# A change to a kernel

A Trainium2 kernel in raw Bass. Each change is traced through the code before it is run; then its result is given, and at the end why.

## The inputs

From the reference program:

~~~python
kernel_name = 'mk_adj_resnorm_d1_adj_r2_406f9f'
_drawn_inputs = setup_inputs
def setup_inputs(seed: int=0):
    np.random.seed(seed)
    _w = jnp.asarray
    def _rec_inputs():
        import jax
        import jax.numpy as jnp
        _gk = jax.random.key(seed)
        x = -0.0001538 + 1 * jax.random.normal(jax.random.fold_in(_gk, 1), (32, 256, 384), jnp.float32)
        _a = jax.random.bernoulli(jax.random.fold_in(_gk, 2), 0.0078125, (32, 256, 256))
        _af = _a.astype(jnp.float32)
        _af = _af * jax.random.uniform(jax.random.fold_in(_gk, 3), (32, 256, 256), jnp.float32, 0.05, 0.999992)
        adj = _af
        return (x, adj)
    x, adj = _rec_inputs()
    def _L0_gnn_setup():
        import jax, jax.numpy as jnp
        import numpy as np
        B, N, D, H = (8, 512, 384, 12)
        HD = D // H
        def _split_heads(x):
            b, n, _ = x.shape
            return x.reshape(b, n, H, HD).transpose(0, 2, 1, 3)
        key = jax.random.key(seed)
        ks = jax.random.split(key, 10)
        input_graph = jax.random.normal(ks[0], (B, N, D), dtype=jnp.float32)
        u = jax.random.uniform(ks[1], (B, N, N), dtype=jnp.float32)
        keep = jax.random.uniform(ks[2], (B, N, N)) < 0.15
        adj = jnp.where(keep, u, 0.0)
        s = 1.0 / np.sqrt(D)
        Wq = jax.random.normal(ks[3], (D, D), dtype=jnp.float32) * s
        bq = jnp.zeros((D,), dtype=jnp.float32)
        Wk = jax.random.normal(ks[4], (D, D), dtype=jnp.float32) * s
        bk = jnp.zeros((D,), dtype=jnp.float32)
        Wv = jax.random.normal(ks[5], (D, D), dtype=jnp.float32) * s
        bv = jnp.zeros((D,), dtype=jnp.float32)
        beta = jnp.asarray(0.1, dtype=jnp.float32)
        return {'input_graph': input_graph, 'adj': adj, 'Wq': Wq, 'bq': bq, 'Wk': Wk, 'bk': bk, 'Wv': Wv, 'bv': bv, 'beta': beta}
    _L0_gnn_all = _L0_gnn_setup()
    _L0_gnn_in = {k: v for k, v in _L0_gnn_all.items() if k in ('Wq', 'bq', 'Wk', 'bk', 'Wv', 'bv', 'beta')}
    del _L0_gnn_all
    return {'x': x, 'adj': adj, 'L0_gnn_Wq': _L0_gnn_in['Wq'], 'L0_gnn_bq': _L0_gnn_in['bq'], 'L0_gnn_Wk': _L0_gnn_in['Wk'], 'L0_gnn_bk': _L0_gnn_in['bk'], 'L0_gnn_Wv': _L0_gnn_in['Wv'], 'L0_gnn_bv': _L0_gnn_in['bv'], 'L0_gnn_beta': _L0_gnn_in['beta']}
def setup_inputs(seed=0):
    import zlib
    import numpy as np
    out = dict(_drawn_inputs(seed))
    spreads = {'L0_gnn_bq': (0.0, 0.322), 'L0_gnn_bk': (0.0, 0.8), 'L0_gnn_bv': (0.0, 0.1)}
    factors = {}
    for name, (base, spread) in spreads.items():
        noise = np.random.default_rng([zlib.crc32(name.encode()), seed]).standard_normal(out[name].shape)
        drawn = base * np.exp(spread * noise) if base else spread * noise
        out[name] = jnp.asarray(drawn.astype(out[name].dtype))
    for name, factor in factors.items():
        out[name] = (out[name] * factor).astype(out[name].dtype)
    return out
~~~

## The kernel

This version passes the check below.

~~~python
from contextlib import ExitStack
import concourse.bass as bass
from concourse import mybir
F32 = mybir.dt.float32
F32R = mybir.dt.float32r
I32 = mybir.dt.int32
ALU = mybir.AluOpType
ACT = mybir.ActivationFunctionType
P = 128
MASKED = -9.0e15
BIG = 3.0e38
EPS = 1e-5
RSQRT_SEED = 0x5F3759DF
NEWTON = 3
DMA = 16
def graph_attention_program(nc, x, adj, wq, bq, wk, bk, wv, bv, beta, out):
    B, N, D = x.shape
    HD = 32
    H = D // HD
    T = N // P
    C = D // P
    G = D // P
    J = P // HD
    NH = 4
    NX = 6
    XB = 5
    HV = 8
    NJ = 4
    NP = 8
    CHAIN = 4 * NEWTON + 2
    scale = float(HD) ** -0.5
    def by_blocks(n, h):
        return n < B - 1 and h % 3 != 2
    def jobs_of(n, h):
        if n < B - 1:
            jobs = {
                0: (("O", 1, n - 2),),
                1: (("X", 0, n + 2), ("K", 0, n + 1)),
                2: (("G", 1, n - 2), ("Q", 0, n + 1)),
                3: (("K", 1, n + 1),),
                4: (("O", 2, n - 2),),
                5: (("V", 0, n + 1),),
                6: (("G", 2, n - 2), ("Q", 1, n + 1)),
                7: (("X", 1, n + 2), ("Q", 2, n + 1)),
                8: (("O", 0, n - 1),),
                9: (("X", 2, n + 2), ("K", 2, n + 1)),
                10: (("G", 0, n - 1),),
                11: (("V", 1, n + 1),),
            }
        else:
            jobs = {
                0: (("O", 1, n - 2),),
                1: (("O", 2, n - 2),),
                2: (("G", 1, n - 2),),
                3: (("G", 2, n - 2),),
                5: (("O", 0, n),),
                7: (("G", 0, n),),
                8: (("O", 0, n - 1),),
                9: (("O", 1, n - 1),),
                10: (("G", 0, n - 1), ("G", 1, n - 1)),
                11: (("O", 2, n - 1), ("O", 1, n)),
            }
        turn = () if by_blocks(n, h) else (("T", h, n),)
        return turn + tuple(job for job in jobs.get(h, ()) if 0 <= job[2] < B)
    first_jobs = tuple(("X", c, 0) for c in range(C))
    first_jobs += tuple(("Q", g, 0) for g in range(G)) + (("K", 0, 0),)
    second_jobs = tuple(("K", g, 0) for g in range(1, G))
    second_jobs += tuple(("V", t, 0) for t in range(T)) + tuple(("X", c, 1) for c in range(C))
    last_jobs = (("G", 2, B - 2), ("G", 1, B - 1), ("O", 2, B - 1), ("G", 2, B - 1))
    ring = [*first_jobs, *second_jobs, *(job for n in range(B) for h in range(H) for job in jobs_of(n, h)), *last_jobs]
    place = {job: r for r, job in enumerate(ring)}
    turned_before = [0]
    for step in range(B * H):
        turned_before.append(turned_before[-1] + (not by_blocks(step // H, step % H)))
    heads_slot = {job[1:]: i % 2 for i, job in enumerate([job for job in ring if job[0] == "O"])}
    def on_act(job):
        return job[0] in "QVXO" or (job[0] == "T" and (job[2] < B - 1 or job[1] % 2 == 1))
    def on_dve(job):
        return job[0] in "KXG" or (job[0] == "T" and not on_act(job))
    act_taken, dve_taken = [0], [0]
    for job in ring:
        act_taken.append(act_taken[-1] + on_act(job))
        dve_taken.append(dve_taken[-1] + on_dve(job))
    x_v = x.rearrange("b (t p) d -> b p t d", p=P)
    adj_v = adj.rearrange("b (t p) k -> b p t k", p=P)
    out_v = out.rearrange("b (t p) d -> b p t d", p=P)
    ctx = ExitStack()
    with ctx:
        def sb(name, shape, dt=F32):
            return ctx.enter_context(nc.sbuf_tensor(name, shape, dt))
        def sem(name):
            return ctx.enter_context(nc.semaphore(name))
        blocks = sb("blocks", [P, 2, 2 * J, HV, T, HD])
        w_raw = blocks[:, 1, :, :, :, :].rearrange("p k h t q -> p (k h t q)")[:, 0:3 * C * D].rearrange(
            "p (n c d) -> p n c d", n=3, c=C)
        w_high = sb("w_high", [P, 3, C, D], F32R)
        w_low = sb("w_low", [P, 3, C, D], F32R)
        qk_bias = sb("qk_bias", [P, 2, G])
        bv_row = sb("bv_row", [P, D])
        beta_col = sb("beta_col", [P, 1])
        ident = sb("ident", [P, P])
        x_sb = sb("x_sb", [P, XB, T, D])
        adj_sb = sb("adj_sb", [P, 2, T, N])
        adj_beta = sb("adj_beta", [P, T, N])
        bias_sb = sb("bias_sb", [P, 2, T, N])
        xt_high = sb("xt_high", [P, 2, C, N], F32R)
        xt_low = sb("xt_low", [P, 2, C, N], F32R)
        qk = sb("qk", [P, 2, 2, G, N])
        v_sb = sb("v_sb", [P, 3, T, D])
        neg_scores = sb("neg_scores", [P, T * NH, N])
        neg_max = sb("neg_max", [P, 2, T, H])
        probs = sb("probs", [P, T * NX, N])
        row_sum = sb("row_sum", [P, 2, T, H])
        inv_sum = sb("inv_sum", [P, 2, T, H])
        probs_t = sb("probs_t", [P, NP, T, N])
        shuffled = sb("shuffled", [P, 2, T, J, HV, T, HD])
        heads_t = sb("heads_t", [P, 2, N])
        att = sb("att", [P, 2, T, D])
        y_sb = sb("y_sb", [P, T, D])
        stats = sb("stats", [P, T, 6])
        mean_var = sb("mean_var", [P, T, 2])
        var_eps = sb("var_eps", [P, T])
        half_bits = sb("half_bits", [P, T], I32)
        rstd = sb("rstd", [P, T])
        nt_a = sb("nt_a", [P, T])
        nt_b = sb("nt_b", [P, T])
        nt_c = sb("nt_c", [P, T])
        shift = sb("shift", [P, T])
        last_stats = sb("last_stats", [P, 2 * T, 6])
        last_mean_var = sb("last_mean_var", [P, 2 * T, 2])
        last_half = sb("last_half", [P, 2 * T], I32)
        last_var, last_rstd, last_a, last_b, last_shift = (
            sb(f"last_{name}", [P, 2 * T]) for name in ("var", "rstd", "a", "b", "shift"))
        o_sb = sb("o_sb", [P, 2, T, D])
        def bank(name):
            return ctx.enter_context(nc.psum_tensor(name, [P, 512], F32))
        s_bank = [bank(f"s_bank{j}") for j in range(J)]
        j_bank = [bank(f"j_bank{n}") for n in range(NJ)]
        w_in = [sem(f"w_in{n}") for n in range(3)]
        qk_bias_in = sem("qk_bias_in")
        small_in = sem("small_in")
        x_in = [sem(f"x_in{n}") for n in range(XB)]
        adj_in = [sem(f"adj_in{n}") for n in range(2)]
        out_done = [sem(f"out_done{n}") for n in range(2)]
        ident_zero = sem("ident_zero")
        ident_ready = sem("ident_ready")
        bias_scaled = sem("bias_scaled")
        w_high_ready = sem("w_high_ready")
        w_low_ready = sem("w_low_ready")
        job_ready = sem("job_ready")
        taken_a = sem("taken_a")
        taken_v = sem("taken_v")
        scores_ready = sem("scores_ready")
        max_ready = sem("max_ready")
        exp_ready = sem("exp_ready")
        blocks_ready = sem("blocks_ready")
        shuffled_in = [sem(f"shuffled_in{n}") for n in range(2)]
        inv_ready = sem("inv_ready")
        not_edge_ready = sem("not_edge_ready")
        adj_beta_ready = sem("adj_beta_ready")
        bias_ready = sem("bias_ready")
        res_ready = sem("res_ready")
        y_ready = sem("y_ready")
        stats_ready = sem("stats_ready")
        moments_ready = sem("moments_ready")
        var_ready = sem("var_ready")
        half_ready = sem("half_ready")
        chain = sem("chain")
        normed = sem("normed")
        last_chain = sem("last_chain")
        last_shift_ready = sem("last_shift_ready")
        last_normed_v = sem("last_normed_v")
        last_normed_a = sem("last_normed_a")
        passed_v, passed_p = sem("passed_v"), sem("passed_p")
        def wait(eng, s, value):
            if value > 0:
                eng.wait_ge(s, value)
        def wait_taken(eng, r):
            wait(eng, taken_a, act_taken[r + 1])
            wait(eng, taken_v, dve_taken[r + 1])
        def wait_job(eng, job):
            eng.wait_ge(job_ready, place[job] + 1)
        def place_of(n, h):
            if n == B - 1 and h < HV:
                half = shuffled[:, n % 2, :, :, :, :, :].rearrange("p k a h t q -> p (k a h t q)")
                return (half[:, h * T * N:(h + 1) * T * N].rearrange("p (k q) -> p k q", k=T), ("O", 2, n - 2))
            i = J * n + (h // 3 if n < B - 1 else h - HV)
            before = i - NP
            return (probs_t[:, i % NP, :, :], ("O", (3 * (before % J) + 2) // J, before // J) if before >= 0 else None)
        def wait_probs_free(eng, s):
            if s >= NX:
                before = s - NX
                if by_blocks(before // H, before % H):
                    wait(eng, blocks_ready, before + 1 - turned_before[before])
                else:
                    wait_job(eng, ("T", before % H, before // H))
        block = ctx.enter_context(nc.Block())
        @block.sync
        def _(sp):
            def load_w(n):
                sp.dma_start(w_raw[:, n, :, :], (wq, wk, wv)[n].rearrange("(c p) n -> p c n", p=P)).then_inc(w_in[n], DMA)
            def load_x(n):
                wait(sp, y_ready, n - XB + 1)
                sp.dma_start(x_sb[:, n % XB, :, :], x_v[n]).then_inc(x_in[n % XB], DMA)
            def load_adj(n):
                wait(sp, bias_ready, n - 1)
                sp.dma_start(adj_sb[:, n % 2, :, :], adj_v[n]).then_inc(adj_in[n % 2], DMA)
            def shuffle(n):
                sp.wait_ge(blocks_ready, HV * (n + 1))
                if n >= 2:
                    wait_job(sp, ("O", 2, n - 2))
                for c in range(J):
                    for a in range(J):
                        src = blocks[HD * a:HD * (a + 1), n % 2, c:2 * J:J, :, :, :]
                        sp.dma_start(shuffled[HD * c:HD * (c + 1), n % 2, :, a, :, :, :], src).then_inc(shuffled_in[n % 2], DMA)
            def store(n):
                sp.wait_ge(normed, T * (n + 1))
                sp.dma_start(out_v[n], o_sb[:, n % 2, :, :]).then_inc(out_done[n % 2], DMA)
            load_x(0)
            load_w(0)
            load_w(1)
            load_adj(0)
            load_w(2)
            load_x(1)
            load_adj(1)
            load_x(2)
            load_x(3)
            load_adj(2)
            for n in range(B - 1):
                shuffle(n)
                if n + 3 < B:
                    load_adj(n + 3)
                if n >= 3:
                    store(n - 3)
                if n + 4 < B:
                    load_x(n + 4)
            store(B - 4)
            store(B - 3)
            for i, n in ((0, B - 2), (1, B - 1)):
                sp.wait_ge(last_normed_v, i + 1)
                sp.dma_start(out_v[n, :, 0, :], o_sb[:, n % 2, 0, :]).then_inc(out_done[n % 2], DMA)
                sp.wait_ge(last_normed_a, i + 1)
                sp.dma_start(out_v[n, :, 1, :], o_sb[:, n % 2, 1, :]).then_inc(out_done[n % 2], DMA)
            for n in range(2):
                sp.wait_ge(out_done[n], DMA * (B // 2 - 1 + T))
        @block.tensor
        def _(pe):
            def project(kind, a, n, b):
                if a == 0 and kind in "QKV" and n == 0:
                    pe.wait_ge(w_high_ready, 1 + "QKV".index(kind))
                wait(pe, taken_v, dve_taken[place["X", C - 1, n] + 1])
                q = "QKV".index(kind)
                m = 0
                for wp, xp in ((w_high, xt_high), (w_high, xt_low), (w_low, xt_high)):
                    if wp is w_low and n == 0:
                        pe.wait_ge(w_low_ready, 1 + q)
                    for c in range(C):
                        if kind == "V":
                            mm = pe.matmul(b[:, 0:D], xp[:, n % 2, c, a * P:(a + 1) * P], wp[:, q, c, :],
                                           start=(m == 0), stop=(m == 3 * C - 1))
                        else:
                            mm = pe.matmul(b[:, 0:N], wp[:, q, c, a * P:(a + 1) * P], xp[:, n % 2, c, :],
                                           start=(m == 0), stop=(m == 3 * C - 1))
                        m += 1
                return mm
            def turn_x(c, n, b):
                if c == 0:
                    pe.wait_ge(x_in[n % XB], (n // XB + 1) * DMA)
                for t in range(T):
                    mm = pe.transpose(b[:, t * P:(t + 1) * P], x_sb[:, n % XB, t, c * P:(c + 1) * P], ident[:, :])
                return mm
            def values(g, n, b):
                if n < B - 1:
                    pe.wait_ge(shuffled_in[n % 2], (n // 2 + 1) * J * J * DMA)
                wait_taken(pe, max(place["T", h, n] for h in range(J * g, J * (g + 1)) if not by_blocks(n, h)))
                wait(pe, taken_a, act_taken[place["V", T - 1, n] + 1])
                for k in range(T):
                    for j in range(J):
                        h = J * g + j
                        if by_blocks(n, h):
                            probs_k = shuffled[:, n % 2, k, :, h - h // 3, :, :]
                        else:
                            probs_k = place_of(n, h)[0][:, k, :]
                            if n < B - 1:
                                probs_k = probs_k.rearrange("p (t a q) -> p a t q", t=T, a=J)
                        mm = pe.matmul(b[HD * j:HD * (j + 1), 0:N], v_sb[:, n % 3, k, h * HD:(h + 1) * HD],
                                       probs_k, start=(k == 0), stop=(k == T - 1))
                return mm
            def turn_heads(g, n, b):
                wait(pe, taken_a, act_taken[place["O", g, n] + 1])
                for t in range(T):
                    mm = pe.transpose(b[:, t * P:(t + 1) * P], heads_t[:, heads_slot[g, n], t * P:(t + 1) * P], ident[:, :])
                return mm
            def turn(h, n, b):
                s = H * n + h
                pe.wait_ge(exp_ready, T * (s + 1))
                for t in range(T):
                    for k in range(T):
                        mm = pe.transpose(b[:, k * N + t * P:k * N + (t + 1) * P],
                                          probs[:, (T * s + t) % (T * NX), k * P:(k + 1) * P], ident[:, :])
                return mm
            def run(job):
                kind, a, n = job
                r = place[job]
                b = j_bank[r % NJ]
                if r >= NJ:
                    wait_taken(pe, r - NJ)
                if kind == "T":
                    mm = turn(a, n, b)
                elif kind == "X":
                    mm = turn_x(a, n, b)
                elif kind == "O":
                    mm = values(a, n, b)
                elif kind == "G":
                    mm = turn_heads(a, n, b)
                else:
                    mm = project(kind, a, n, b)
                mm.then_inc(job_ready, 1)
            def scores(n, g):
                wait_taken(pe, place["K", g, n])
                wait(pe, max_ready, T * (H * n + J * g))
                for t in range(T):
                    for j in range(J):
                        rows = slice(HD * j, HD * (j + 1))
                        mm = pe.matmul(s_bank[j][:, t * N:(t + 1) * N], qk[rows, n % 2, 0, g, t * P:(t + 1) * P],
                                       qk[rows, n % 2, 1, g, :], start=True, stop=True)
                        if t == T - 1:
                            mm.then_inc(scores_ready, 1)
            pe.wait_ge(ident_ready, 1)
            for job in first_jobs:
                run(job)
            scores(0, 0)
            for job in second_jobs:
                run(job)
            for n in range(B):
                for h in range(H):
                    jobs = jobs_of(n, h)
                    if not by_blocks(n, h):
                        run(jobs[0])
                        jobs = jobs[1:]
                    for job in jobs:
                        run(job)
                    if h % J == 0:
                        if h < H - J:
                            scores(n, h // J + 1)
                        elif n + 1 < B:
                            scores(n + 1, 0)
            for job in last_jobs:
                run(job)
        @block.scalar
        def _(act):
            def exps(s):
                n, h = s // H, s % H
                wait_probs_free(act, s)
                for t in range(T):
                    act.wait_ge(max_ready, T * s + t + 1)
                    nc.scalar.activation(probs[:, (T * s + t) % (T * NX), :], neg_scores[:, (T * s + t) % (T * NH), :],
                                         ACT.Exp, bias=neg_max[:, n % 2, t, h:h + 1], scale=-1.0,
                                         accum_out=row_sum[:, n % 2, t, h:h + 1]).then_inc(exp_ready, 1)
            def take(job):
                kind, a, n = job
                if not on_act(job):
                    return
                b = j_bank[place[job] % NJ]
                wait_job(act, job)
                if kind == "T":
                    copy, left = place_of(n, a)
                    if left:
                        wait_job(act, left)
                    ins = nc.scalar.activation(copy, b[:, :].rearrange("p (k q) -> p k q", k=T),
                                               ACT.Identity)
                elif kind == "Q":
                    ins = nc.scalar.activation(qk[:, n % 2, 0, a, :], b[:, 0:N], ACT.Identity, bias=qk_bias[:, 0, a:a + 1])
                elif kind == "V":
                    ins = nc.scalar.activation(v_sb[:, n % 3, a, :], b[:, 0:D], ACT.Identity)
                elif kind == "X":
                    ins = nc.scalar.activation(xt_high[:, n % 2, a, :], b[:, 0:N], ACT.Identity)
                else:
                    heads, values = heads_t[:, heads_slot[a, n], :], b[:, 0:N]
                    if n < B - 1:
                        heads = heads.rearrange("p (t a q) -> p a t q", t=T, a=J)
                        values = values.rearrange("p (a t q) -> p a t q", t=T, a=J)
                    ins = nc.scalar.activation(heads, values, ACT.Identity)
                ins.then_inc(taken_a, 1)
            def weights_high(n):
                act.wait_ge(w_in[n], DMA)
                nc.scalar.activation(w_high[:, n, :, :], w_raw[:, n, :, :], ACT.Identity,
                                     scale=scale if n == 0 else 1.0).then_inc(w_high_ready, 1)
            with nc.allow_non_contiguous_dma("a few small biases"):
                for n, b in enumerate((bq, bk)):
                    act.dma_start(qk_bias[:, n, :], b.rearrange("(g p) -> p g", p=P)).then_inc(qk_bias_in, DMA)
                act.dma_start(beta_col[:, :], beta.to_broadcast([P, 1])).then_inc(small_in, DMA)
                act.dma_start(bv_row[:, :], bv.rearrange("(a d) -> a d", a=1).to_broadcast([P, D])).then_inc(small_in, DMA)
            for job in first_jobs[:C]:
                take(job)
            weights_high(0)
            act.wait_ge(bias_scaled, 1)
            take(first_jobs[C])
            weights_high(1)
            for job in first_jobs[C + 1:]:
                take(job)
            weights_high(2)
            for h in range(2):
                exps(h)
            for job in second_jobs:
                take(job)
            for n in range(B):
                for h in range(H):
                    s = H * n + h
                    if s + 2 < B * H:
                        exps(s + 2)
                    for job in jobs_of(n, h):
                        take(job)
            for job in last_jobs:
                take(job)
            act.wait_ge(last_shift_ready, 1)
            for i, n in ((0, B - 2), (1, B - 1)):
                act.wait_ge(out_done[n % 2], DMA * (B // 2 - 1))
                nc.scalar.activation(o_sb[:, n % 2, 1, :], att[:, n % 2, 1, :], ACT.Identity, scale=last_rstd[:, T * i + 1:T * i + 2],
                                     bias=last_shift[:, T * i + 1:T * i + 2]).then_inc(last_normed_a, 1)
        @block.vector
        def _(dve):
            def take_wait():
                dve.sem_inc(passed_v, 1)
            def maxima(s):
                n, h = s // H, s % H
                dve.wait_ge(scores_ready, s + 1)
                if h == 0:
                    dve.wait_ge(bias_ready, n + 1)
                for t in range(T):
                    wait(dve, exp_ready, T * (s - NH) + t + 1)
                    take_wait()
                    nc.vector.tensor_tensor_reduce(
                        neg_scores[:, (T * s + t) % (T * NH), :], s_bank[h % J][:, t * N:(t + 1) * N],
                        bias_sb[:, n % 2, t, :], -1.0, BIG, ALU.add, ALU.min,
                        neg_max[:, n % 2, t, h:h + 1]).then_inc(max_ready, 1)
            def take(job):
                kind, a, n = job
                if not on_dve(job):
                    return
                b = j_bank[place[job] % NJ]
                if kind == "T":
                    wait_job(dve, job)
                    copy, left = place_of(n, a)
                    if left:
                        wait_job(dve, left)
                    ins = nc.vector.tensor_copy(copy, b[:, :].rearrange("p (k q) -> p k q", k=T))
                elif kind == "K":
                    wait_job(dve, job)
                    ins = nc.vector.tensor_scalar(qk[:, n % 2, 1, a, :], b[:, 0:N], qk_bias[:, 1, a:a + 1], None, ALU.add)
                elif kind == "X":
                    dve.wait_ge(taken_a, act_taken[place[job] + 1])
                    ins = nc.vector.tensor_tensor(xt_low[:, n % 2, a, :], b[:, 0:N], xt_high[:, n % 2, a, :].bitcast(F32),
                                                  ALU.subtract)
                else:
                    wait_job(dve, job)
                    dve.wait_ge(inv_ready, G * n + a + 1)
                    wait(dve, y_ready, n - 1)
                    ins = nc.vector.tensor_tensor(
                        att[:, n % 2, :, a * P:(a + 1) * P].rearrange("p t (j d) -> p t j d", j=J),
                        b[:, 0:N].rearrange("p (t j d) -> p t j d", t=T, j=J),
                        inv_sum[:, n % 2, :, J * a:J * (a + 1)].unsqueeze(3).to_broadcast([P, T, J, HD]), ALU.mult)
                ins.then_inc(taken_v, 1)
            def turn_blocks(n, h):
                dve.wait_ge(exp_ready, T * (H * n + h + 1))
                if h == 0 and n >= 2:
                    dve.wait_ge(shuffled_in[n % 2], n // 2 * J * J * DMA)
                slot = T * (H * n + h) % (T * NX)
                nc.vector.transpose(blocks[:, n % 2, :, h - h // 3, :, :].rearrange("p k t q -> p t k q"),
                                    probs[:, slot:slot + T, :].rearrange("p t (k q) -> p t k q", q=HD)).then_inc(blocks_ready, 1)
            def invert(n, g):
                dve.wait_ge(exp_ready, T * (H * n + J * (g + 1)))
                nc.vector.reciprocal(inv_sum[:, n % 2, :, J * g:J * (g + 1)],
                                     row_sum[:, n % 2, :, J * g:J * (g + 1)]).then_inc(inv_ready, 1)
            def edges(n):
                dve.wait_ge(adj_in[n % 2], (n // 2 + 1) * DMA)
                nc.vector.tensor_scalar(bias_sb[:, n % 2, :, :], adj_sb[:, n % 2, :, :], 0.0, MASKED,
                                        ALU.is_le, ALU.mult).then_inc(not_edge_ready, 1)
            def moments(n, t):
                if t == 0:
                    dve.wait_ge(y_ready, n + 1)
                nc.vector.bn_stats(stats[:, t, :], y_sb[:, t, :]).then_inc(stats_ready, 1)
            def gather_moments(n):
                wait(dve, normed, T * n)
                for t in range(T):
                    dve.wait_ge(stats_ready, T * n + t + 1)
                    take_wait()
                    nc.vector.bn_aggr(mean_var[:, t, :], stats[:, t, :]).then_inc(moments_ready, 1)
            def seed(n):
                dve.wait_ge(var_ready, n + 1)
                nc.vector.tensor_scalar(half_bits[:, :], var_eps[:, :].bitcast(I32), 1, None,
                                        ALU.logical_shift_right).then_inc(half_ready, 1)
            def norm_last():
                step = [0]
                lasts = ((0, B - 2), (1, B - 1))
                def link(ins, after=True):
                    step[0] += 1
                    ins.then_inc(last_chain, 1)
                    if after:
                        dve.wait_ge(last_chain, step[0])
                        take_wait()
                for i, n in lasts:
                    if i == 1:
                        for job in last_jobs[2:]:
                            take(job)
                    dve.wait_ge(taken_v, max(dve_taken[place["G", g, n] + 1] for g in range(G)))
                    dve.wait_ge(res_ready, n + 1)
                    y = att[:, n % 2, :, :]
                    link(nc.vector.tensor_tensor(y, y, x_sb[:, n % XB, :, :], ALU.add))
                    for t in range(T):
                        link(nc.vector.bn_stats(last_stats[:, T * i + t, :], y[:, t, :]), t == T - 1)
                    for t in range(T):
                        link(nc.vector.bn_aggr(last_mean_var[:, T * i + t, :], last_stats[:, T * i + t, :]), t == T - 1)
                link(nc.vector.tensor_scalar(last_var[:, :], last_mean_var[:, :, 1], 1.0, EPS, ALU.mult, ALU.add))
                link(nc.vector.tensor_scalar(last_half[:, :], last_var[:, :].bitcast(I32), 1, None,
                                             ALU.logical_shift_right))
                link(nc.vector.tensor_scalar(last_rstd[:, :].bitcast(I32), last_half[:, :], -1.0, float(RSQRT_SEED),
                                             ALU.mult, ALU.add))
                for _ in range(NEWTON):
                    link(nc.vector.scalar_tensor_tensor(last_a[:, :], last_rstd[:, :], -0.5, last_rstd[:, :],
                                                        ALU.mult, ALU.mult))
                    link(nc.vector.tensor_tensor(last_b[:, :], last_a[:, :], last_var[:, :], ALU.mult))
                    link(nc.vector.scalar_tensor_tensor(last_rstd[:, :], last_b[:, :], 1.5, last_rstd[:, :],
                                                        ALU.add, ALU.mult))
                nc.vector.scalar_tensor_tensor(last_shift[:, :], last_mean_var[:, :, 0], -1.0, last_rstd[:, :],
                                               ALU.mult, ALU.mult).then_inc(last_shift_ready, 1)
                dve.wait_ge(last_shift_ready, 1)
                take_wait()
                for i, n in lasts:
                    dve.wait_ge(out_done[n % 2], DMA * (B // 2 - 1))
                    take_wait()
                    nc.vector.tensor_scalar(o_sb[:, n % 2, 0, :], att[:, n % 2, 0, :], last_rstd[:, T * i:T * i + 1],
                                            last_shift[:, T * i:T * i + 1], ALU.mult, ALU.add).then_inc(last_normed_v, 1)
            def weights_low(n):
                dve.wait_ge(w_high_ready, n + 1)
                if n == 0:
                    ins = nc.vector.scalar_tensor_tensor(w_low[:, n, :, :], w_raw[:, n, :, :], scale,
                                                         w_high[:, n, :, :].bitcast(F32), ALU.mult, ALU.subtract)
                else:
                    ins = nc.vector.tensor_tensor(w_low[:, n, :, :], w_raw[:, n, :, :], w_high[:, n, :, :].bitcast(F32),
                                                  ALU.subtract)
                ins.then_inc(w_low_ready, 1)
            for job in first_jobs[:C]:
                take(job)
            dve.wait_ge(qk_bias_in, 2 * DMA)
            nc.vector.tensor_scalar(qk_bias[:, 0, :], qk_bias[:, 0, :], scale, None, ALU.mult).then_inc(bias_scaled, 1)
            weights_low(0)
            edges(0)
            weights_low(1)
            for job in first_jobs[C:]:
                take(job)
            maxima(0)
            take(second_jobs[0])
            maxima(1)
            take(second_jobs[1])
            weights_low(2)
            for s in range(2, J):
                maxima(s)
            for job in second_jobs[2:]:
                take(job)
            for n in range(B):
                for h in range(H):
                    s = H * n + h
                    if h % J == 1:
                        for ahead in (s + 3, s + 4):
                            if ahead < B * H:
                                maxima(ahead)
                        for job in jobs_of(n, h):
                            take(job)
                    elif h % J == 2:
                        for job in jobs_of(n, h):
                            if job[0] in "TG":
                                take(job)
                    if h % J in (2, 3) and s + 4 < B * H:
                        maxima(s + 4)
                    if by_blocks(n, h):
                        turn_blocks(n, h)
                    if h == 0 and n + 1 < B:
                        edges(n + 1)
                    if h % J == 0:
                        if h > 0:
                            invert(n, h // J - 1)
                        elif n >= 1:
                            invert(n - 1, G - 1)
                    if h == 10 and n >= 2:
                        for t in range(T):
                            moments(n - 2, t)
                        gather_moments(n - 2)
                    if h == 11 and n >= 2:
                        seed(n - 2)
                    if h % J != 1:
                        for job in jobs_of(n, h):
                            if h % J != 2 or job[0] not in "TG":
                                take(job)
            invert(B - 1, G - 1)
            for job in last_jobs[:2]:
                take(job)
            norm_last()
        @block.gpsimd
        def _(pool):
            def take_wait():
                pool.sem_inc(passed_p, 1)
            nc.gpsimd.memset(ident[:, :], 0.0).then_inc(ident_zero, 1)
            pool.wait_ge(ident_zero, 1)
            nc.gpsimd.affine_select(out=ident[:, :], in_=ident[:, :], compare_op=ALU.not_equal, fill=1.0, base=0,
                                    pattern=[[-1, P]], channel_multiplier=1).then_inc(ident_ready, 1)
            pool.wait_ge(small_in, 2 * DMA)
            def bias(n):
                pool.wait_ge(adj_in[n % 2], (n // 2 + 1) * DMA)
                wait(pool, bias_ready, n)
                take_wait()
                nc.gpsimd.tensor_scalar(adj_beta[:, :, :], adj_sb[:, n % 2, :, :], 0.0, beta_col[:, 0:1],
                                        ALU.max, ALU.mult).then_inc(adj_beta_ready, 1)
                pool.wait_ge(adj_beta_ready, n + 1)
                pool.wait_ge(not_edge_ready, n + 1)
                nc.gpsimd.tensor_tensor(bias_sb[:, n % 2, :, :], adj_beta[:, :, :], bias_sb[:, n % 2, :, :],
                                        ALU.add).then_inc(bias_ready, 1)
            def residual(n):
                pool.wait_ge(x_in[n % XB], (n // XB + 1) * DMA)
                pool.wait_ge(job_ready, place["X", C - 1, n] + 1)
                nc.gpsimd.tensor_tensor(x_sb[:, n % XB, :, :], x_sb[:, n % XB, :, :],
                                        bv_row[:, :].unsqueeze(1).to_broadcast([P, T, D]), ALU.add).then_inc(res_ready, 1)
            def add_residual(n):
                pool.wait_ge(taken_v, max(dve_taken[place["G", g, n] + 1] for g in range(G)))
                pool.wait_ge(res_ready, n + 1)
                wait(pool, normed, T * n)
                nc.gpsimd.tensor_tensor(y_sb[:, :, :], att[:, n % 2, :, :], x_sb[:, n % XB, :, :], ALU.add).then_inc(y_ready, 1)
            def layer_norm(n):
                step = [0]
                def link(ins):
                    step[0] += 1
                    ins.then_inc(chain, 1)
                    pool.wait_ge(chain, CHAIN * n + step[0])
                    take_wait()
                pool.wait_ge(moments_ready, T * (n + 1))
                take_wait()
                nc.gpsimd.tensor_scalar(var_eps[:, :], mean_var[:, :, 1], 1.0, EPS, ALU.mult, ALU.add).then_inc(var_ready, 1)
                pool.wait_ge(var_ready, n + 1)
                pool.wait_ge(half_ready, n + 1)
                take_wait()
                link(nc.gpsimd.tensor_scalar(rstd[:, :].bitcast(I32), half_bits[:, :], -1.0, float(RSQRT_SEED),
                                             ALU.mult, ALU.add))
                for _ in range(NEWTON):
                    link(nc.gpsimd.tensor_tensor(nt_a[:, :], rstd[:, :], rstd[:, :], ALU.mult))
                    link(nc.gpsimd.tensor_tensor(nt_b[:, :], nt_a[:, :], var_eps[:, :], ALU.mult))
                    link(nc.gpsimd.tensor_scalar(nt_c[:, :], nt_b[:, :], -0.5, 1.5, ALU.mult, ALU.add))
                    link(nc.gpsimd.tensor_tensor(rstd[:, :], rstd[:, :], nt_c[:, :], ALU.mult))
                link(nc.gpsimd.tensor_tensor(shift[:, :], mean_var[:, :, 0], rstd[:, :], ALU.mult))
                assert step[0] == CHAIN
                wait(pool, out_done[n % 2], (n // 2) * DMA)
                take_wait()
                for t in range(T):
                    nc.gpsimd.tensor_scalar(o_sb[:, n % 2, t, :], y_sb[:, t, :], rstd[:, t:t + 1], shift[:, t:t + 1],
                                            ALU.mult, ALU.subtract).then_inc(normed, 1)
            bias(0)
            residual(0)
            for n in range(B):
                if n + 1 < B:
                    bias(n + 1)
                if n + 1 < B:
                    residual(n + 1)
                if n >= 2:
                    add_residual(n - 2)
                    layer_norm(n - 2)
_INS = ["x", "adj", "L0_gnn_Wq", "L0_gnn_bq", "L0_gnn_Wk", "L0_gnn_bk", "L0_gnn_Wv", "L0_gnn_bv", "L0_gnn_beta"]
def kernel(**inputs):
    import numpy as _np
    import concourse.bacc as _bacc
    from concourse import mybir as _mybir
    from concourse.bass_utils import run_bass_kernel_spmd as _run
    nc = _bacc.Bacc("TRN2", target_bir_lowering=False, num_devices=1)
    arrays, args = {}, []
    for name in _INS:
        a = _np.ascontiguousarray(inputs[name])
        if a.ndim == 0 or name.endswith("beta"):
            a = a.reshape(1, 1)
        arrays[f"in_{name}_dram"] = a
        args.append(nc.dram_tensor(f"in_{name}_dram", a.shape, _mybir.dt.from_np(a.dtype), kind="ExternalInput").ap())
    shape = inputs["x"].shape
    args.append(nc.dram_tensor("out_0_dram", shape, _mybir.dt.float32, kind="ExternalOutput").ap())
    graph_attention_program(nc, *args)
    r = _run(nc, [arrays], core_ids=[0])
    return r.results[0]["out_0_dram"]
~~~

## The check

Each version is built for the chip and then run in the instruction-level simulator with its race detector on. The run must end, and the outputs must be finite and agree with the reference within bounds. A version can fail by a data race, a semaphore race, a deadlock, NaN or inf, wrong values, a read of memory that it has not written, or a refusal by the build. The simulator fills memory that was never written with NaN and refuses most reads of bytes that still belong to an earlier tile.

## Change 1, to the kernel above

~~~diff
--- before.py
+++ after.py
@@ -22,15 +22,15 @@
     G = D // P
     J = P // HD
     NH = 4
-    NX = 6
+    NX = 5
     XB = 5
-    HV = 8
+    HV = 10
     NJ = 4
-    NP = 8
+    NP = 4
     CHAIN = 4 * NEWTON + 2
     scale = float(HD) ** -0.5
     def by_blocks(n, h):
-        return n < B - 1 and h % 3 != 2
+        return n < B - 1 and h < HV
     def jobs_of(n, h):
         if n < B - 1:
             jobs = {
@@ -39,9 +39,9 @@
                 2: (("G", 1, n - 2), ("Q", 0, n + 1)),
                 3: (("K", 1, n + 1),),
                 4: (("O", 2, n - 2),),
-                5: (("V", 0, n + 1),),
-                6: (("G", 2, n - 2), ("Q", 1, n + 1)),
-                7: (("X", 1, n + 2), ("Q", 2, n + 1)),
+                5: (("X", 1, n + 2), ("Q", 1, n + 1)),
+                6: (("G", 2, n - 2), ("Q", 2, n + 1)),
+                7: (("V", 0, n + 1),),
                 8: (("O", 0, n - 1),),
                 9: (("X", 2, n + 2), ("K", 2, n + 1)),
                 10: (("G", 0, n - 1),),
@@ -74,9 +74,9 @@
         turned_before.append(turned_before[-1] + (not by_blocks(step // H, step % H)))
     heads_slot = {job[1:]: i % 2 for i, job in enumerate([job for job in ring if job[0] == "O"])}
     def on_act(job):
-        return job[0] in "QVXO" or (job[0] == "T" and (job[2] < B - 1 or job[1] % 2 == 1))
+        return job[0] in "QKVXO" or (job[0] == "T" and (job[2] < B - 1 or job[1] % 2 == 1))
     def on_dve(job):
-        return job[0] in "KXG" or (job[0] == "T" and not on_act(job))
+        return job[0] in "XG" or (job[0] == "T" and not on_act(job))
     act_taken, dve_taken = [0], [0]
     for job in ring:
         act_taken.append(act_taken[-1] + on_act(job))
@@ -101,7 +101,6 @@
         ident = sb("ident", [P, P])
         x_sb = sb("x_sb", [P, XB, T, D])
         adj_sb = sb("adj_sb", [P, 2, T, N])
-        adj_beta = sb("adj_beta", [P, T, N])
         bias_sb = sb("bias_sb", [P, 2, T, N])
         xt_high = sb("xt_high", [P, 2, C, N], F32R)
         xt_low = sb("xt_low", [P, 2, C, N], F32R)
@@ -116,7 +115,11 @@
         shuffled = sb("shuffled", [P, 2, T, J, HV, T, HD])
         heads_t = sb("heads_t", [P, 2, N])
         att = sb("att", [P, 2, T, D])
-        y_sb = sb("y_sb", [P, T, D])
+        def att_of(n):
+            if n < B - 1:
+                return att[:, n % 2, :, :]
+            return blocks[:, n % 2, :, :, :, :].rearrange("p k h t q -> p (k h t q)")[:, 0:T * D].rearrange(
+                "p (t d) -> p t d", t=T)
         stats = sb("stats", [P, T, 6])
         mean_var = sb("mean_var", [P, T, 2])
         var_eps = sb("var_eps", [P, T])
@@ -184,9 +187,9 @@
             if n == B - 1 and h < HV:
                 half = shuffled[:, n % 2, :, :, :, :, :].rearrange("p k a h t q -> p (k a h t q)")
                 return (half[:, h * T * N:(h + 1) * T * N].rearrange("p (k q) -> p k q", k=T), ("O", 2, n - 2))
-            i = J * n + (h // 3 if n < B - 1 else h - HV)
-            before = i - NP
-            return (probs_t[:, i % NP, :, :], ("O", (3 * (before % J) + 2) // J, before // J) if before >= 0 else None)
+            i = (H - HV) * n + h - HV
+            left = ("O", h // J, n - NP // (H - HV))
+            return (probs_t[:, i % NP, :, :], left if left in place else None)
         def wait_probs_free(eng, s):
             if s >= NX:
                 before = s - NX
@@ -272,13 +275,14 @@
             def values(g, n, b):
                 if n < B - 1:
                     pe.wait_ge(shuffled_in[n % 2], (n // 2 + 1) * J * J * DMA)
-                wait_taken(pe, max(place["T", h, n] for h in range(J * g, J * (g + 1)) if not by_blocks(n, h)))
+                if not by_blocks(n, J * g + J - 1):
+                    wait_taken(pe, place["T", J * g + J - 1, n])
                 wait(pe, taken_a, act_taken[place["V", T - 1, n] + 1])
                 for k in range(T):
                     for j in range(J):
                         h = J * g + j
                         if by_blocks(n, h):
-                            probs_k = shuffled[:, n % 2, k, :, h - h // 3, :, :]
+                            probs_k = shuffled[:, n % 2, k, :, h, :, :]
                         else:
                             probs_k = place_of(n, h)[0][:, k, :]
                             if n < B - 1:
@@ -369,8 +373,9 @@
                         wait_job(act, left)
                     ins = nc.scalar.activation(copy, b[:, :].rearrange("p (k q) -> p k q", k=T),
                                                ACT.Identity)
-                elif kind == "Q":
-                    ins = nc.scalar.activation(qk[:, n % 2, 0, a, :], b[:, 0:N], ACT.Identity, bias=qk_bias[:, 0, a:a + 1])
+                elif kind in "QK":
+                    q = "QK".index(kind)
+                    ins = nc.scalar.activation(qk[:, n % 2, q, a, :], b[:, 0:N], ACT.Identity, bias=qk_bias[:, q, a:a + 1])
                 elif kind == "V":
                     ins = nc.scalar.activation(v_sb[:, n % 3, a, :], b[:, 0:D], ACT.Identity)
                 elif kind == "X":
@@ -400,9 +405,11 @@
             for job in first_jobs[C + 1:]:
                 take(job)
             weights_high(2)
-            for h in range(2):
-                exps(h)
-            for job in second_jobs:
+            exps(0)
+            for job in second_jobs[:2]:
+                take(job)
+            exps(1)
+            for job in second_jobs[2:]:
                 take(job)
             for n in range(B):
                 for h in range(H):
@@ -416,7 +423,7 @@
             act.wait_ge(last_shift_ready, 1)
             for i, n in ((0, B - 2), (1, B - 1)):
                 act.wait_ge(out_done[n % 2], DMA * (B // 2 - 1))
-                nc.scalar.activation(o_sb[:, n % 2, 1, :], att[:, n % 2, 1, :], ACT.Identity, scale=last_rstd[:, T * i + 1:T * i + 2],
+                nc.scalar.activation(o_sb[:, n % 2, 1, :], att_of(n)[:, 1, :], ACT.Identity, scale=last_rstd[:, T * i + 1:T * i + 2],
                                      bias=last_shift[:, T * i + 1:T * i + 2]).then_inc(last_normed_a, 1)
         @block.vector
         def _(dve):
@@ -445,9 +452,6 @@
                     if left:
                         wait_job(dve, left)
                     ins = nc.vector.tensor_copy(copy, b[:, :].rearrange("p (k q) -> p k q", k=T))
-                elif kind == "K":
-                    wait_job(dve, job)
-                    ins = nc.vector.tensor_scalar(qk[:, n % 2, 1, a, :], b[:, 0:N], qk_bias[:, 1, a:a + 1], None, ALU.add)
                 elif kind == "X":
                     dve.wait_ge(taken_a, act_taken[place[job] + 1])
                     ins = nc.vector.tensor_tensor(xt_low[:, n % 2, a, :], b[:, 0:N], xt_high[:, n % 2, a, :].bitcast(F32),
@@ -455,9 +459,10 @@
                 else:
                     wait_job(dve, job)
                     dve.wait_ge(inv_ready, G * n + a + 1)
-                    wait(dve, y_ready, n - 1)
+                    if n < B - 1:
+                        wait(dve, normed, T * (n - 1))
                     ins = nc.vector.tensor_tensor(
-                        att[:, n % 2, :, a * P:(a + 1) * P].rearrange("p t (j d) -> p t j d", j=J),
+                        att_of(n)[:, :, a * P:(a + 1) * P].rearrange("p t (j d) -> p t j d", j=J),
                         b[:, 0:N].rearrange("p (t j d) -> p t j d", t=T, j=J),
                         inv_sum[:, n % 2, :, J * a:J * (a + 1)].unsqueeze(3).to_broadcast([P, T, J, HD]), ALU.mult)
                 ins.then_inc(taken_v, 1)
@@ -466,7 +471,7 @@
                 if h == 0 and n >= 2:
                     dve.wait_ge(shuffled_in[n % 2], n // 2 * J * J * DMA)
                 slot = T * (H * n + h) % (T * NX)
-                nc.vector.transpose(blocks[:, n % 2, :, h - h // 3, :, :].rearrange("p k t q -> p t k q"),
+                nc.vector.transpose(blocks[:, n % 2, :, h, :, :].rearrange("p k t q -> p t k q"),
                                     probs[:, slot:slot + T, :].rearrange("p t (k q) -> p t k q", q=HD)).then_inc(blocks_ready, 1)
             def invert(n, g):
                 dve.wait_ge(exp_ready, T * (H * n + J * (g + 1)))
@@ -479,7 +484,7 @@
             def moments(n, t):
                 if t == 0:
                     dve.wait_ge(y_ready, n + 1)
-                nc.vector.bn_stats(stats[:, t, :], y_sb[:, t, :]).then_inc(stats_ready, 1)
+                nc.vector.bn_stats(stats[:, t, :], att[:, n % 2, t, :]).then_inc(stats_ready, 1)
             def gather_moments(n):
                 wait(dve, normed, T * n)
                 for t in range(T):
@@ -505,7 +510,7 @@
                             take(job)
                     dve.wait_ge(taken_v, max(dve_taken[place["G", g, n] + 1] for g in range(G)))
                     dve.wait_ge(res_ready, n + 1)
-                    y = att[:, n % 2, :, :]
+                    y = att_of(n)
                     link(nc.vector.tensor_tensor(y, y, x_sb[:, n % XB, :, :], ALU.add))
                     for t in range(T):
                         link(nc.vector.bn_stats(last_stats[:, T * i + t, :], y[:, t, :]), t == T - 1)
@@ -529,7 +534,7 @@
                 for i, n in lasts:
                     dve.wait_ge(out_done[n % 2], DMA * (B // 2 - 1))
                     take_wait()
-                    nc.vector.tensor_scalar(o_sb[:, n % 2, 0, :], att[:, n % 2, 0, :], last_rstd[:, T * i:T * i + 1],
+                    nc.vector.tensor_scalar(o_sb[:, n % 2, 0, :], att_of(n)[:, 0, :], last_rstd[:, T * i:T * i + 1],
                                             last_shift[:, T * i:T * i + 1], ALU.mult, ALU.add).then_inc(last_normed_v, 1)
             def weights_low(n):
                 dve.wait_ge(w_high_ready, n + 1)
@@ -547,16 +552,11 @@
             weights_low(0)
             edges(0)
             weights_low(1)
-            for job in first_jobs[C:]:
-                take(job)
             maxima(0)
-            take(second_jobs[0])
-            maxima(1)
-            take(second_jobs[1])
             weights_low(2)
-            for s in range(2, J):
+            for s in range(1, J):
                 maxima(s)
-            for job in second_jobs[2:]:
+            for job in second_jobs:
                 take(job)
             for n in range(B):
                 for h in range(H):
@@ -606,14 +606,12 @@
                                     pattern=[[-1, P]], channel_multiplier=1).then_inc(ident_ready, 1)
             pool.wait_ge(small_in, 2 * DMA)
             def bias(n):
-                pool.wait_ge(adj_in[n % 2], (n // 2 + 1) * DMA)
-                wait(pool, bias_ready, n)
-                take_wait()
-                nc.gpsimd.tensor_scalar(adj_beta[:, :, :], adj_sb[:, n % 2, :, :], 0.0, beta_col[:, 0:1],
+                pool.wait_ge(not_edge_ready, n + 1)
+                nc.gpsimd.tensor_scalar(adj_sb[:, n % 2, :, :], adj_sb[:, n % 2, :, :], 0.0, beta_col[:, 0:1],
                                         ALU.max, ALU.mult).then_inc(adj_beta_ready, 1)
                 pool.wait_ge(adj_beta_ready, n + 1)
-                pool.wait_ge(not_edge_ready, n + 1)
-                nc.gpsimd.tensor_tensor(bias_sb[:, n % 2, :, :], adj_beta[:, :, :], bias_sb[:, n % 2, :, :],
+                take_wait()
+                nc.gpsimd.tensor_tensor(bias_sb[:, n % 2, :, :], adj_sb[:, n % 2, :, :], bias_sb[:, n % 2, :, :],
                                         ALU.add).then_inc(bias_ready, 1)
             def residual(n):
                 pool.wait_ge(x_in[n % XB], (n // XB + 1) * DMA)
@@ -623,8 +621,7 @@
             def add_residual(n):
                 pool.wait_ge(taken_v, max(dve_taken[place["G", g, n] + 1] for g in range(G)))
                 pool.wait_ge(res_ready, n + 1)
-                wait(pool, normed, T * n)
-                nc.gpsimd.tensor_tensor(y_sb[:, :, :], att[:, n % 2, :, :], x_sb[:, n % XB, :, :], ALU.add).then_inc(y_ready, 1)
+                nc.gpsimd.tensor_tensor(att[:, n % 2, :, :], att[:, n % 2, :, :], x_sb[:, n % XB, :, :], ALU.add).then_inc(y_ready, 1)
             def layer_norm(n):
                 step = [0]
                 def link(ins):
@@ -650,7 +647,7 @@
                 wait(pool, out_done[n % 2], (n // 2) * DMA)
                 take_wait()
                 for t in range(T):
-                    nc.gpsimd.tensor_scalar(o_sb[:, n % 2, t, :], y_sb[:, t, :], rstd[:, t:t + 1], shift[:, t:t + 1],
+                    nc.gpsimd.tensor_scalar(o_sb[:, n % 2, t, :], att[:, n % 2, t, :], rstd[:, t:t + 1], shift[:, t:t + 1],
                                             ALU.mult, ALU.subtract).then_inc(normed, 1)
             bias(0)
             residual(0)
~~~

### Trace

1. The diff in order.
 - Constants: `NX` 6→5, `HV` 8→10, `NP` 8→4. `by_blocks` becomes `h < HV`.
 - `jobs_of`: X1 moves to h=5 with Q1, Q2 to h=6, V0 to h=7.
 - `on_act`/`on_dve`: K moves to the scalar queue.
 - `adj_beta` and `y_sb` go. `att_of(31)` lies in `blocks[:, 1]`.
 - `place_of`: new index and new `left`.
 - `values`: one T wait, index `h`.
 - Scalar take covers QK, the start order changes, and the final norm reads `att_of`.
 - Vector: K branch gone, G waits on `normed`, `blocks` index h, moments read `att`, the start order changes.
 - Pool: `bias` works in place in `adj_sb`; the residual and norm use `att`.

2. Space per partition, in bytes: blocks 40960, w_high and w_low 27648, x_sb 15360, adj_sb and bias_sb 8192, xt pair 12288, qk 12288, v_sb 9216, neg_scores 8192, probs 10240, probs_t 8192, shuffled 40960, heads_t 2048, att 6144, o_sb 6144. That makes 207872. bv_row 1536, ident 512, neg_max, row_sum and inv_sum 576, qk_bias and beta 28 give 210524. The norm columns add 344, so 210868. The Trainium skill's SBUF page leaves about 208 KiB, 212992. About 2.1 KB remain, enough even if some twenty-five small tensors are each rounded up to 32 B. `w_raw` needs 3456 of a half's 5120 elements. It fits.

3. Does `place_of` stay in bounds with the right release? For n<31 only h=10,11 reach it: i=2n+h-10, slots 0,1 for even n and 2,3 for odd n. The earlier tenant is n-2, read by O2(n-2), and `left` is ("O",2,n-2). For n=0,1 it is not in `place`, giving None. O2(n-2) runs at (n,4), before T10 at (n,10). For n=31, h=9 ends at element 5120, exactly the shuffled half.

4. Could T0(31) deadlock? Vector waits for O2(29), at step (31,1). PE runs T0, O1(29), T1, O2(29) at r..r+3; O2 waits only for taken r-1. T1 needs exp(31,1), issued on scalar at (30,11). `scores(31,1)` between them needs maxima through (31,3), done at (30,11). No cycle.

5. Block path: ten transposes per batch match `HV * (n + 1)`. Heads 8 and 9 use `shuffled[..., h, ...]`, 10 and 11 use `place_of`. In `values`, g=0,1 for n<31 have only block heads, covered by `shuffled_in`; g=2 waits for T11, whose cumulative counts include T10. For n=31 the group's last T covers its three predecessors on both queues. Closed.

6. `NX = 5`: at step s scalar issues exps(s+2), reusing the pair of s-3. For a block head the wait is `before + 1 - turned_before[before]`: before=12 gives 13-2=11, the eleventh transpose, (1,0). For h=10,11 it waits for the T job. Pair starts 2s mod 10 are 0,2,4,6,8, so `slot:slot + T` never wraps. Vector's step s-3 needs nothing from scalar later than its own step s-3, so the ring moves.

7. Does `scores` still see Q? It waits only for K's place. K0(n+1) is at h=1, Q0 at h=2, scores(n+1,0) at h=8. In a middle batch from batch 2 on O0 at h=8 waits for r-4: V0, Q2, G2, Q1, so Q1 is taken and Q0 before it. In batch 0 the last job is V0; r-4 passes Q2, Q1, X1 to K1, still after Q0. In batch 30, r-4 is Q1 again. Scores for g=1 come at (n+1,0), far past Q1 at h=5; K2 follows Q2. Closed by the bank wait.

8. K on scalar: its bias column comes from `qk_bias_in`, awaited by vector before `bias_scaled`, which scalar awaits before Q0. The PSUM bank is released through `wait_taken`, which counts both queues. Vector's removed K takes were in ring order with the rest; the remaining X, G and T takes still match `dve_taken`.

9. The start: vector does weights_low(0), edges(0), weights_low(1), then maxima(0). Scalar takes Q0, weights_high(1), Q1, Q2, K0, weights_high(2), exps(0). scores(0,0) needs K0 taken, which needs weights_low(1): present. weights_low(2) needs weights_high(2), ahead of exps(0). V0 needs weights_low(2), after maxima(0). exps(1) needs maxima(1), with no dependence on V. No cycle.

10. Moved jobs: V0(n+1) at (n,7) replaces v slot of n-2, last read by O2(n-2) at (n,4). X1(n+2) at (n,5) writes the xt slot of n, last read by V1(n) at (n-1,11). X2 remains the last X, so `residual` stays behind all reads of raw x.

11. `adj_sb` in place: pool waits `not_edge_ready`, whose increment follows the vector read, itself behind `adj_in`. The second op waits for `adj_beta_ready`. `load_adj(n)` waits `bias_ready` n-1, after both pool ops on that slot. What order replaces the dropped `bias_ready` wait? Neighbouring batches now use different slots, so none is needed.

12. `att` now lives until the norm. G(a,n) waits `normed` T*(n-1), i.e. layers through n-2. G0(n) at (n+1,10) needs layer n-2, whose seed is at (n,11) and whose store dependency is n-4: no cycle. Pool's norm reads `att` behind `moments_ready`, which follows `y_ready`. For n=30, G0 waits for 58, layers through 28, the last user of slot 0.

13. `att_of(31)` is 768 elements of `blocks[:, 1]`, with no `normed` wait. Could G0(31) at (31,7) overwrite bytes that shuffle(29) still reads? O0(29) at (30,8) waits for `shuffled_in[1]` = 15*256, and G0(31) waits for a later `job_ready`. Batch 30 uses half 0 and batch 31 makes no block transposes. Layer 29 keeps `att` slot 1. Its later readers, norm_last and scalar, use the same function behind `last_chain` and `last_shift_ready`.

14. No fault was found. The riskiest new access is G0(31) writing into `blocks[:, 1]`; `pe.wait_ge(shuffled_in[n % 2], ...)` followed by `wait_job` closes it. Next is Q before scores, closed by `wait_taken(pe, r - NJ)`. The forecast is a pass.

Verdict before the run: it passes the check (chance of passing: 90 in 100).

### Result

The version passed the check. It also gave the right result on a Trainium2 chip.

## Why change 1 passed

A near version deadlocked:

~~~text
DeadlockException: Deadlock detected!
simulate(): machine quiescent with 8 timeline(s) still parked — deadlock:
  Core 0: PL waits for DVE, DVE waits for PL.
  Core 0: PL is stuck at I-17101 (EventSemaphore, just before kernel.py:628): moments_ready (Sem135) is 58 and must be >= 60. DVE I-15149 (BNStatsAggregate, kernel.py:487) would add 1, but comes 13 instructions after I-15126, where DVE is stuck; 1 more instruction would add to it.
  Core 0: DVE is stuck at I-15126 (TensorTensor, kernel.py:458): normed (Sem139) is 58 and must be >= 60. PL I-17150 (TensorScalarPtr, kernel.py:644) would add 1, but comes 32 instructions after I-17101, where PL is stuck; 1 more instruction would add to it.
[cut]
~~~

From that version to this one (the hunks that bear on the fault; 3 others are left out):

~~~diff
--- before.py
+++ after.py
@@ -116,4 +116,9 @@
         heads_t = sb("heads_t", [P, 2, N])
         att = sb("att", [P, 2, T, D])
+        def att_of(n):
+            if n < B - 1:
+                return att[:, n % 2, :, :]
+            return blocks[:, n % 2, :, :, :, :].rearrange("p k h t q -> p (k h t q)")[:, 0:T * D].rearrange(
+                "p (t d) -> p t d", t=T)
         stats = sb("stats", [P, T, 6])
         mean_var = sb("mean_var", [P, T, 2])
@@ -455,7 +460,8 @@
                     wait_job(dve, job)
                     dve.wait_ge(inv_ready, G * n + a + 1)
-                    wait(dve, normed, T * (n - 1))
+                    if n < B - 1:
+                        wait(dve, normed, T * (n - 1))
                     ins = nc.vector.tensor_tensor(
-                        att[:, n % 2, :, a * P:(a + 1) * P].rearrange("p t (j d) -> p t j d", j=J),
+                        att_of(n)[:, :, a * P:(a + 1) * P].rearrange("p t (j d) -> p t j d", j=J),
                         b[:, 0:N].rearrange("p (t j d) -> p t j d", t=T, j=J),
                         inv_sum[:, n % 2, :, J * a:J * (a + 1)].unsqueeze(3).to_broadcast([P, T, J, HD]), ALU.mult)
~~~

The delicate place is G0(31), which the `jobs_of` table puts at step (31,7). `att` is now live until the pool norm reads it, so an `att` write must wait until the layer two back is normed.

The near version applied `wait(dve, normed, T * (n - 1))` to n=31 too: 2·30 = 60, which includes layer 29. The vector queue issues layer 29's `moments` and `gather_moments` only at (31,10), behind that wait. Its message shows exactly this: DVE holds at `normed` 58 of 60, and the `moments_ready` increment comes 13 instructions later. PL holds at `moments_ready` 58 of 60. The value 60 fits only n=31; that the instruction is G0 is likely, since it is the first G job of that batch.

Here `if n < B - 1:` skips the wait, and `att_of(31)` puts the result in `blocks[:, 1]`, leaving layer 29 its `att` slot. Those bytes are free: O0(29) on PE waits for `shuffled_in[1]` = 15·256 = 3840, and G0(31) waits for a later `job_ready`. For G0(30) at (31,10) the wait is 58; layer 28's moments and seed are issued at (30,10) and (30,11), so it can be met.

The deciding rule, an in-order queue must not wait on work behind it, comes from the code's issue order and the message. The near version on a chip: not run.

The trace in hindsight. Step 13 decided it: it noted that G0(31) has no `normed` wait and closed the overwrite of `blocks[:, 1]` through 15*256 and `job_ready`. Step 12 closed the wait for the other batches, with 58 for n=30. Neither step says that keeping the wait for n=31 would need 60 and stall the vector queue; the near run supplies that. Recounted: 210868 bytes with about 2,000 left, the release target O2(n-2), count 11 for before=12, and O0's r-4 job Q1 in middle batches from batch 2 on and in batch 30. The pass settles the space doubt of step 2 for the build, and the chip run gave the right result. No step rested on left-out lines.

To carry over. When a buffer's lifetime is extended and its writer gains a wait on the later reader, evaluate that wait for the batches whose job schedule differs, and check that everything it needs is issued ahead of it on the waiting queue. If the last batch is exempted by using other memory, trace who last read those bytes.
